# A change to a kernel

A Trainium2 kernel in raw Bass. Each change is traced through the code before it is run; then its result is given, and at the end why.

## The inputs

From the reference program:

~~~python
kernel_name = 'mk_dlrm_tower_d1_rec_r8_c8d6f2'
~~~

The reference program's inputs, by name, type and shape:

~~~text
r_gnn_feature: float32 [1024, 128]
ids: int32 [1024, 33]
tbl_0: float32 [1250, 128]
tbl_1: float32 [1000, 128]
tbl_2: float32 [125000, 128]
tbl_3: float32 [1250, 128]
tbl_4: float32 [1000, 128]
tbl_5: float32 [1250, 128]
tbl_6: float32 [1000, 128]
tbl_7: float32 [1000, 128]
tbl_8: float32 [12500, 128]
tbl_9: float32 [1000, 128]
tbl_10: float32 [1250, 128]
tbl_11: float32 [1000, 128]
tbl_12: float32 [1250, 128]
tbl_13: float32 [1250, 128]
tbl_14: float32 [1250, 128]
tbl_15: float32 [1000, 128]
tbl_16: float32 [1250, 128]
tbl_17: float32 [1250, 128]
tbl_18: float32 [12500, 128]
tbl_19: float32 [1000, 128]
tbl_20: float32 [1250, 128]
tbl_21: float32 [1000, 128]
tbl_22: float32 [1000, 128]
tbl_23: float32 [12500, 128]
tbl_24: float32 [1250, 128]
tbl_25: float32 [1250, 128]
tbl_26: float32 [12500, 128]
tbl_27: float32 [12500, 128]
tbl_28: float32 [1000, 128]
tbl_29: float32 [1000, 128]
tbl_30: float32 [1000, 128]
tbl_31: float32 [12500, 128]
tbl_32: float32 [12500, 128]
W_top1: float32 [384, 512]
b_top1: float32 [512]
W_top2: float32 [512, 256]
b_top2: float32 [256]
W_top3: float32 [256, 1]
L0_rec_attn_W: float32 [128, 128]
L0_rec_attn_b: float32 [128]
~~~

## The kernel

This version passes the check below. Lines that stand in the diff are not repeated here, as marked.

~~~python
import concourse.bass as bass
from concourse import mybir
from contextlib import ExitStack
BATCH, FIELDS, DIM, GNN = 1024, 33, 128, 128
VOCAB = [1250, 1000, 125000, 1250, 1000, 1250, 1000, 1000, 12500, 1000, 1250, 1000, 1250, 1250, 1250, 1000, 1250,
         1250, 12500, 1000, 1250, 1000, 1000, 12500, 1250, 1250, 12500, 12500, 1000, 1000, 1000, 12500, 12500]
HIDDEN1, HIDDEN2 = 512, 256
def dlrm_tower_kernel(nc, gnn_t, ids, tables, w_top1, b_top1, w_top2, b_top2, w_top3, attn_w_t, attn_b, out):
    fp32, fp32r, int32, uint32 = mybir.dt.float32, mybir.dt.float32r, mybir.dt.int32, mybir.dt.uint32
    ALU, ACT, AX = mybir.AluOpType, mybir.ActivationFunctionType, mybir.AxisListType
    P = 128
    TILES = BATCH // P
    SHIFTS = (FIELDS - 1) // 2
    PAIRS = SHIFTS * FIELDS
    HALF = PAIRS // 2
    WRAPPED = FIELDS + SHIFTS
    GROUPS, QUADS = 4, P // 4
    ITERS = QUADS // 2
    ROWS = 2 * GROUPS
    UNITS = ROWS // 2
    FINAL = 16
    FSTEPS = P // FINAL
    CHUNK = FINAL // 2
# ... lines 24 to 34 stand in the diff
        def sb(name, shape, dt=fp32):
            return ctx.enter_context(nc.sbuf_tensor(name, shape, dt))
        def sem(name):
# ... lines 38 to 46 stand in the diff
        zeros = sb("zeros", [P, GROUPS])
        weights = sb("weights", [P, FIELDS * (WRAPPED + 1)])
        weight_parts = sb("weight_parts", [P, FIELDS, PARTS], fp32r)
        weights_t = sb("weights_t", [P, EVEN, P], fp32r)
        field_parts = sb("field_parts", [P, 2, CHUNK, DIM], fp32r)
        weighted = sb("weighted", [P, FINAL, FIELDS])
# ... lines 53 to 58 stand in the diff
        w3 = sb("w3", [P, HIDDEN2 // P])
        b1 = sb("b1", [P, HIDDEN1 // P])
        b2 = sb("b2", [P, HIDDEN2 // P])
        neg_max = sb("neg_max", [P, 2])
# ... lines 63 to 69 stand in the diff
        index_loaded = sem("index_loaded")
        consts_loaded = sem("consts_loaded")
# ... lines 72 to 90 stand in the diff
        softmax_step = sem("softmax_step")
        parts_ready = sem("parts_ready")
        weights_filled = sem("weights_filled")
        weights_copied = sem("weights_copied")
        final_filled = sem("final_filled")
        final_multiplied = sem("final_multiplied")
        final_summed = sem("final_summed")
        ONE = 1
        fields_filled = sem("fields_filled")
        fields_copied = sem("fields_copied")
# ... lines 101 to 125 stand in the diff
                        for part, source in enumerate((raw_scratch, low_scratch, raw_scratch)):
                            src = source[bass.ds(P * T + FINAL * k + CHUNK * c, CHUNK), :, :]
                            dst = field_parts[part * FIELDS:(part + 1) * FIELDS, c, :, :].bitcast(fp32)
                            sp.dma_start(dst, src.rearrange("b j d -> j b d")).then_inc(parts_loaded[c], 16)
# ... lines 130 to 137 stand in the diff
                if has_prev:
                    load_parts(T - 1)
                if has_next:
                    store_rows(T + 1)
            load_index(0)
            sp.dma_start(attn_w[:, :], attn_w_t).then_inc(consts_loaded, 16)
            sp.dma_start(attn_bias[:, :], attn_b).then_inc(consts_loaded, 16)
            sp.dma_start(gnn[:, :], gnn_t).then_inc(consts_loaded, 16)
            sp.dma_start(w1[:, :, :], w_top1.rearrange("(k p) n -> p k n", p=P)).then_inc(tower_loaded, 16)
            sp.dma_start(w2[:, :, :], w_top2.rearrange("(k p) n -> p k n", p=P)).then_inc(tower_loaded, 16)
            sp.dma_start(w3[:, :], w_top3).then_inc(tower_loaded, 16)
            sp.dma_start(b1[:, :], b_top1).then_inc(tower_loaded, 16)
            sp.dma_start(b2[:, :], b_top2).then_inc(tower_loaded, 16)
            store_rows(0)
            tile(0, False, True)
# ... lines 153 to 160 stand in the diff
        def _(pool):
            def gather(T, f):
                if f == 0:
                    wait(pool, index_loaded, 16 * (T + 1))
                    if not (isinstance(T, int) and T == 0):
                        wait_apart(pool, (fields_filled, TGROUPS * T), (raw_stored, 16 * T),
                                   (low_made, LOW_PART_STEPS * T))
# ... lines 168 to 178 stand in the diff
                                      gnn[:, bass.ts(T, P)].rearrange("p (g t) -> p g t", g=GROUPS)
                                      [:, :, bass.ds(t, 1)].rearrange("p g o -> p (g o)")).then_inc(gnn_col_ready, 1)
# ... lines 181 to 193 stand in the diff
            nc.gpsimd.memset(zeros[:, :], 0.0)
            nc.gpsimd.memset(gnn_col[:, :, :, :], 0.0).then_inc(ident_zeroed, 1)
            pool.wait_ge(ident_zeroed, 2)
            nc.gpsimd.affine_select(out=ident[:, :], in_=ident[:, :], compare_op=ALU.not_equal, fill=1.0, base=0,
                                    pattern=[[-1, P]], channel_multiplier=1).then_inc(ident_made, 1)
            pool.wait_ge(consts_loaded, 48)
            tile(0, True)
            with pool.Fori(1, TILES - 1) as T:
                tile(T, True)
            tile(TILES - 1, False)
        @block.vector
        def _(dve):
            def wrap_fields(T):
                dve.wait_ge(fields_copied, TGROUPS * (T + 1))
                f = fields[:, bass.ds(T % 2, 1), :, :].rearrange("p o b f -> p (o b) f")
# ... lines 209 to 257 stand in the diff
                f = fields[:, bass.ds(T % 2, 1), bass.ds(FINAL * k, FINAL), 0:FIELDS].rearrange(
# ... lines 259 to 265 stand in the diff
                                        ALU.add).then_inc(final_summed, 1)
            def tile(T, has_prev, has_next):
# ... lines 268 to 311 stand in the diff
                act.wait_ge(neg_max_ready, T + 1)
                at = weights[:, :].rearrange("p (i w) -> p w i", w=WRAPPED + 1)[:, 1:1 + SHIFTS, :]
                nc.scalar.activation(at.rearrange("p (c k) i -> p c k i", c=2),
                                     scores_psum[:, :, 0:HALF].rearrange("p c (k i) -> p c k i", i=FIELDS),
                                     ACT.Exp, bias=neg_max[:, 1:2], accum_out=total[:, 0:1]).then_inc(exp_done, 1)
            def copy_weights(T, m):
                n = min(4, FIELDS - 4 * m)
                act.wait_ge(weights_filled, TGROUPS * T + m + 1)
                nc.scalar.activation(weights_t[0:PARTS, 4 * m:4 * m + n, :],
                                     side_psum[0:PARTS, m % 2, 0:n * P].rearrange("p (i b) -> p i b", b=P),
                                     ACT.Copy).then_inc(weights_copied, 1)
            def copy_fields(T, m):
                n = min(4, FIELDS - 4 * m)
                act.wait_ge(fields_filled, TGROUPS * T + m + 1)
# ... lines 326 to 417 stand in the diff
                    if not (isinstance(T, int) and T <= 1):
                        pe.wait_ge(final_multiplied, FSTEPS * (T - 1) + ONE)
                    else:
                        wait(pe, fields_copied, TGROUPS * T)
                elif m >= 2:
                    pe.wait_ge(fields_copied, TGROUPS * T + m - 1)
                for f in range(4 * m, min(4 * m + 4, FIELDS)):
                    last = nc.tensor.transpose(side_psum[:, m % 2, (f - 4 * m) * P:(f - 4 * m + 1) * P],
                                               rows[:, f, :], ident[:, :])
                last.then_inc(fields_filled, 1)
            def final(T, k):
                step = FSTEPS * T + k
                pe.wait_ge(weights_copied, TGROUPS * (T + 1))
                pe.wait_ge(final_multiplied, step + ONE)
                for c in range(2):
                    pe.wait_ge(parts_loaded[c], 48 * (step + 1))
                    for b in range(CHUNK):
                        at = weights_t[0:PARTS, :, bass.ds(FINAL * k + CHUNK * c + b, 1)].rearrange("p i o -> p (i o)")
# ... lines 436 to 512 stand in the diff
    from concourse.bass_utils import run_bass_kernel_spmd
    nc = bacc.Bacc("TRN2", target_bir_lowering=False, num_devices=1)
    arrays = {}
    def dram(name, array):
        array = np.ascontiguousarray(array)
        arrays[name] = array
        return nc.dram_tensor(name, array.shape, mybir.dt.from_np(array.dtype), kind="ExternalInput").ap()
    def columns(vector):
        return np.asarray(vector).reshape(-1, 128).T
    out = nc.dram_tensor("out", (BATCH, 1), mybir.dt.float32, kind="ExternalOutput").ap()
    dlrm_tower_kernel(
        nc,
        gnn_t=dram("gnn_t", np.asarray(inputs["r_gnn_feature"]).T),
        ids=dram("ids", inputs["ids"]),
        tables=[dram(f"tbl_{f}", inputs[f"tbl_{f}"]) for f in range(FIELDS)],
        w_top1=dram("w_top1", inputs["W_top1"]),
        b_top1=dram("b_top1", columns(inputs["b_top1"])),
        w_top2=dram("w_top2", inputs["W_top2"]),
        b_top2=dram("b_top2", columns(inputs["b_top2"])),
        w_top3=dram("w_top3", columns(inputs["W_top3"])),
        attn_w_t=dram("attn_w_t", np.asarray(inputs["L0_rec_attn_W"]).T),
        attn_b=dram("attn_b", np.asarray(inputs["L0_rec_attn_b"]).reshape(-1, 1)),
        out=out)
    got = run_bass_kernel_spmd(nc, [arrays], core_ids=[0])
    return got.results[0]["out"]
~~~

## The check

Each version is built for the chip and then run in the instruction-level simulator with its race detector on. The run must end, and the outputs must be finite and agree with the reference within bounds. A version can fail by a data race, a semaphore race, a deadlock, NaN or inf, wrong values, a read of memory that it has not written, or a refusal by the build. The simulator fills memory that was never written with NaN and refuses most reads of bytes that still belong to an earlier tile.

## Change 1, to the kernel above

~~~diff
--- before.py
+++ after.py
@@ -24,11 +24,13 @@
     EVEN = FIELDS + 1
     PARTS = 3 * FIELDS
     TGROUPS = (FIELDS + 3) // 4
-    LOW_PART_STEPS = 4
-    LOW_D = DIM // LOW_PART_STEPS
+    SPLIT = UNITS - 1
+    LOW_PART_STEPS = 3
+    LOW_FIELDS = FIELDS // LOW_PART_STEPS
+    STEP_SLOTS = 8
     U_WEIGHTS, U_FINAL, U_NEXT = 2, 3, 3 + FSTEPS
     GATHERS = FIELDS // U_NEXT
-    assert GATHERS * U_NEXT == FIELDS and U_NEXT + 1 + LOW_PART_STEPS == ITERS
+    assert GATHERS * U_NEXT == FIELDS and U_NEXT + 2 + LOW_PART_STEPS == ITERS
     low_scratch = nc.dram_tensor("low_scratch", (BATCH, FIELDS, DIM), fp32).ap()
     raw_scratch = nc.dram_tensor("raw_scratch", (BATCH, FIELDS, DIM), fp32).ap()
     with ExitStack() as ctx:
@@ -38,9 +40,11 @@
             return ctx.enter_context(nc.semaphore(name))
         index = sb("index", [P, FIELDS], int32)
         rows = sb("rows", [P, FIELDS, DIM])
-        low = sb("low", [P, FIELDS, DIM])
+        low = sb("low", [P, 2, LOW_FIELDS, DIM])
         fields = sb("fields", [P, 2, P, WRAPPED])
         inner = sb("inner", [P, UNITS, 2, PAIRS])
+        inner_high = sb("inner_high", [P, SPLIT, 2, PAIRS], fp32r)
+        inner_low = sb("inner_low", [P, SPLIT, 2, PAIRS], fp32r)
         fm = sb("fm", [P, 2, GROUPS, PAIRS])
         gnn = sb("gnn", [P, BATCH])
         gnn_col = sb("gnn_col", [P, 2, GROUPS, QUADS])
@@ -53,6 +57,8 @@
         attn_out = sb("attn_out", [P, BATCH])
         ident = sb("ident", [P, P])
         attn_w = sb("attn_w", [P, GNN])
+        attn_w_high = sb("attn_w_high", [P, GNN], fp32r)
+        attn_w_low = sb("attn_w_low", [P, GNN], fp32r)
         attn_bias = sb("attn_bias", [P, 1])
         w1 = sb("w1", [P, 3, HIDDEN1])
         w2 = sb("w2", [P, HIDDEN1 // P, HIDDEN2])
@@ -63,7 +69,7 @@
         total = sb("total", [P, 2])
         result = sb("result", [1, BATCH])
         h1 = fields[:, :, :, :].rearrange("p a b f -> p (a b f)")[:, 0:4 * BATCH].rearrange("p (m b) -> p m b", m=4)
-        h2 = low[:, :, :].rearrange("p f d -> p (f d)")[:, 0:2 * BATCH].rearrange("p (m b) -> p m b", m=2)
+        h2 = rows[:, :, :].rearrange("p f d -> p (f d)")[:, 0:2 * BATCH].rearrange("p (m b) -> p m b", m=2)
         main_psum = ctx.enter_context(nc.psum_tensor("main_psum", [P, 2, 2, 512], fp32))
         scores_psum = ctx.enter_context(nc.psum_tensor("scores_psum", [P, 2, 512], fp32))
         side_psum = ctx.enter_context(nc.psum_tensor("side_psum", [P, 2, 512], fp32))
@@ -72,19 +78,24 @@
         tower_loaded = sem("tower_loaded")
         gathered = sem("gathered")
         raw_stored = sem("raw_stored")
-        low_stored = sem("low_stored")
+        low_stored = [sem(f"low_stored{half}") for half in range(2)]
+        LOW_STORES = (2 * 16, 16)
         parts_loaded = [sem(f"parts_loaded{c}") for c in range(2)]
+        last_parts_loaded = [sem(f"last_parts_loaded{c}") for c in range(STEP_SLOTS)]
         stored = sem("stored")
         ident_zeroed = sem("ident_zeroed")
         ident_made = sem("ident_made")
         buffers_cleared = sem("buffers_cleared")
-        products_ready = sem("products_ready")
+        full_ready = sem("full_ready")
+        staged = sem("staged")
+        high_made = sem("high_made")
+        split_ready = sem("split_ready")
+        attn_w_split = sem("attn_w_split")
         main_done = sem("main_done")
         relu_done = sem("relu_done")
         gnn_col_cleared = sem("gnn_col_cleared")
         gnn_col_ready = sem("gnn_col_ready")
-        quad_scored = sem("quad_scored")
-        scores_ready = sem("scores_ready")
+        scored = sem("scored")
         max_ready = sem("max_ready")
         neg_max_ready = sem("neg_max_ready")
         exp_done = sem("exp_done")
@@ -101,25 +112,35 @@
         fields_wrapped = sem("fields_wrapped")
         low_masked = sem("low_masked")
         low_made = sem("low_made")
-        scaled = sem("scaled")
+        w1_summed = sem("w1_summed")
         layer_filled = sem("layer_filled")
         layer_copied = sem("layer_copied")
         waits_passed = sem("waits_passed")
         SOFTMAX_STEPS = 4
+        TOWER_COLUMNS = [slice(0, BATCH // 2), slice(BATCH // 2, BATCH - P), slice(BATCH - P, BATCH)]
+        TOWER_BANKS = (HIDDEN1 + HIDDEN2) // P + 1
+        step_banks = (side_psum, scores_psum)
+        def last_slot(slot):
+            if slot < 2:
+                return field_parts[:, slot, :, :]
+            buffer, at = ((inner_high, slot - 2) if slot < 5 else (inner_low, slot - 5))
+            flat = buffer[:, :, :, :].rearrange("p u r q -> p (u r q)")
+            return flat[:, CHUNK * DIM * at:CHUNK * DIM * (at + 1)].rearrange("p (b d) -> p b d", d=DIM)
         def wait(eng, semaphore, value):
             if not isinstance(value, int) or value > 0:
                 eng.wait_ge(semaphore, value)
         def wait_apart(eng, *waits):
             for semaphore, value in waits:
                 eng.wait_ge(semaphore, value)
-            eng.sem_inc(waits_passed, 1)
+                eng.sem_inc(waits_passed, 1)
         block = ctx.enter_context(nc.Block())
         @block.sync
         def _(sp):
             def load_index(T):
                 sp.dma_start(index[:, :], ids[bass.ts(T, P), :]).then_inc(index_loaded, 16)
             def load_parts(T):
-                wait_apart(sp, (raw_stored, 16 * (T + 1)), (low_stored, 16 * (T + 1)))
+                wait_apart(sp, (raw_stored, 16 * (T + 1)),
+                           *((low_stored[half], LOW_STORES[half] * (T + 1)) for half in range(2)))
                 with sp.Fori(0, FSTEPS) as k:
                     sp.wait_ge(final_filled, FSTEPS * T + k + ONE)
                     for c in range(2):
@@ -130,8 +151,11 @@
             def store_rows(T):
                 sp.wait_ge(gathered, 16 * FIELDS * (T + 1))
                 sp.dma_start(raw_scratch[bass.ts(T, P), :, :], rows[:, :, :]).then_inc(raw_stored, 16)
-                sp.wait_ge(low_made, LOW_PART_STEPS * (T + 1))
-                sp.dma_start(low_scratch[bass.ts(T, P), :, :], low[:, :, :]).then_inc(low_stored, 16)
+                for third in range(LOW_PART_STEPS):
+                    n = LOW_PART_STEPS * T + third
+                    wait_apart(sp, (low_made, n + 1))
+                    dst = low_scratch[bass.ts(T, P), LOW_FIELDS * third:LOW_FIELDS * (third + 1), :]
+                    sp.dma_start(dst, low[:, third % 2, :, :]).then_inc(low_stored[third % 2], 16)
             def tile(T, has_prev, has_next):
                 if has_next:
                     load_index(T + 1)
@@ -153,8 +177,21 @@
             with sp.Fori(1, TILES - 1) as T:
                 tile(T, True, True)
             tile(TILES - 1, True, False)
-            load_parts(TILES - 1)
-            sp.wait_ge(layer_copied, 2 * 7)
+            T = TILES - 1
+            sp.wait_ge(raw_stored, 16 * TILES)
+            for half in range(2):
+                sp.wait_ge(low_stored[half], LOW_STORES[half] * TILES)
+            sp.wait_ge(main_done, BATCH)
+            sp.wait_ge(final_filled, FSTEPS * T + ONE)
+            for chunk in range(2 * FSTEPS):
+                slot = chunk % STEP_SLOTS
+                if chunk >= STEP_SLOTS:
+                    sp.wait_ge(final_filled, FSTEPS * T + (chunk - STEP_SLOTS) // 2 + 1 + ONE)
+                for part, source in enumerate((raw_scratch, low_scratch, raw_scratch)):
+                    src = source[P * T + CHUNK * chunk:P * T + CHUNK * (chunk + 1), :, :]
+                    dst = last_slot(slot)[part * FIELDS:(part + 1) * FIELDS, :, :].bitcast(fp32)
+                    sp.dma_start(dst, src.rearrange("b j d -> j b d")).then_inc(last_parts_loaded[slot], 16)
+            sp.wait_ge(layer_copied, TOWER_BANKS * len(TOWER_COLUMNS))
             sp.dma_start(out.rearrange("b o -> o b"), result[:, :]).then_inc(stored, 16)
             sp.wait_ge(stored, 16)
         @block.gpsimd
@@ -168,11 +205,11 @@
                 nc.gpsimd.indirect_dma_start(
                     out=rows[:, f, :], out_offset=None, in_=tables[f],
                     in_offset=bass.IndirectOffsetOnAxis(ap=index[:, f:f + 1], axis=0)).then_inc(gathered, 16)
-            def set_column(T, t, s, first):
-                q = QUADS * T + t
+            def set_column(T, u, s, first=False):
+                t = 2 * u + s
                 before = QUADS - 2 + s if first else t - 2
-                if not isinstance(q, int) or q > 1:
-                    wait_apart(pool, (quad_scored, q - 1))
+                if not first or s == 0 and not (isinstance(T, int) and T == 0):
+                    wait_apart(pool, (scored, ITERS * T + (0 if first else u)))
                 nc.gpsimd.tensor_copy(gnn_col[:, s, :, bass.ds(before, 1)].rearrange("p g o -> p (g o)"),
                                       zeros[:, :]).then_inc(gnn_col_cleared, 1)
                 nc.gpsimd.tensor_copy(gnn_col[:, s, :, bass.ds(t, 1)].rearrange("p g o -> p (g o)"),
@@ -181,13 +218,13 @@
             def tile(T, has_next):
                 for u in range(U_NEXT):
                     for s in range(2):
-                        set_column(T, 2 * u + s, s, u == 0)
+                        set_column(T, u, s, u == 0)
                     if has_next:
                         for f in range(GATHERS * u, GATHERS * (u + 1)):
                             gather(T + 1, f)
                 with pool.Fori(U_NEXT, ITERS) as u:
                     for s in range(2):
-                        set_column(T, 2 * u + s, s, False)
+                        set_column(T, u, s)
             for f in range(FIELDS):
                 gather(0, f)
             nc.gpsimd.memset(ident[:, :], 0.0).then_inc(ident_zeroed, 1)
@@ -209,49 +246,73 @@
                 nc.vector.tensor_copy(f[:, :, FIELDS:WRAPPED], f[:, :, 0:SHIFTS]).then_inc(fields_wrapped, 1)
                 dve.wait_ge(fields_wrapped, T + 1)
             def product(T, u, n):
-                w = UNITS * ITERS * T + UNITS * u + n
                 t = 2 * u + n // 2
-                wait(dve, main_done, 2 * (w - UNITS + 1))
+                it = ITERS * T + u
+                if not (isinstance(it, int) and it == 0):
+                    if n == 0:
+                        dve.wait_ge(main_done, ROWS * (it - 1) + 2)
+                    else:
+                        dve.wait_ge(split_ready, SPLIT * (it - 1) + n)
                 start = (T % 2) * (P * WRAPPED) + (GROUPS // 2 * (n % 2) * QUADS + t) * WRAPPED
                 row = 2 * P * WRAPPED
                 left = bass.AP(fields, start, [[row, P], [QUADS * WRAPPED, 2], [0, SHIFTS], [1, FIELDS]])
                 right = bass.AP(fields, start + 1, [[row, P], [QUADS * WRAPPED, 2], [1, SHIFTS], [1, FIELDS]])
                 nc.vector.tensor_tensor(inner[:, n, :, :].rearrange("p r (k i) -> p r k i", k=SHIFTS), left, right,
-                                        ALU.mult).then_inc(products_ready, 1)
-            def iteration(T, u, step=None):
-                for n in range(UNITS):
-                    product(T, u, n)
-                    if n == 1 and step is not None:
-                        final(T - 1, step)
-            def make_low(T, quarter):
-                d = bass.ds(LOW_D * quarter, LOW_D)
-                n = LOW_PART_STEPS * T + quarter
-                nc.vector.tensor_scalar(low[:, :, d].bitcast(uint32), rows[:, :, d].bitcast(uint32), 0xFFFFF000,
-                                        None, ALU.bitwise_and).then_inc(low_masked, 1)
+                                        ALU.mult).then_inc(staged if n else full_ready, 1)
+            def remainder(T, u, n):
+                it = ITERS * T + u
+                dve.wait_ge(high_made, SPLIT * it + n)
+                nc.vector.tensor_tensor(inner_low[:, n - 1, :, :], inner[:, n, :, :],
+                                        inner_high[:, n - 1, :, :].bitcast(fp32), ALU.subtract).then_inc(split_ready, 1)
+            def iteration(T, u, between=()):
+                between = list(between) + [None] * 3
+                product(T, u, 0)
+                product(T, u, 1)
+                if between[0]:
+                    between[0]()
+                product(T, u, 2)
+                remainder(T, u, 1)
+                if between[1]:
+                    between[1]()
+                product(T, u, 3)
+                remainder(T, u, 2)
+                if between[2]:
+                    between[2]()
+                remainder(T, u, 3)
+            def make_low(T, third):
+                n = LOW_PART_STEPS * T + third
+                part = rows[:, LOW_FIELDS * third:LOW_FIELDS * (third + 1), :]
+                to = low[:, third % 2, :, :]
+                wait(dve, low_stored[third % 2], LOW_STORES[third % 2] * T + (16 if third == 2 else 0))
+                nc.vector.tensor_scalar(to.bitcast(uint32), part.bitcast(uint32), 0xFFFFF000, None,
+                                        ALU.bitwise_and).then_inc(low_masked, 1)
                 dve.wait_ge(low_masked, n + 1)
-                nc.vector.tensor_tensor(low[:, :, d], rows[:, :, d], low[:, :, d], ALU.subtract).then_inc(low_made, 1)
-            def softmax(T):
-                square = weights[:, 0:FIELDS * WRAPPED].rearrange("p (i j) -> p i j", j=WRAPPED)
-                dve.wait_ge(scores_ready, T + 1)
+                nc.vector.tensor_tensor(to, part, to, ALU.subtract).then_inc(low_made, 1)
+            square = weights[:, 0:FIELDS * WRAPPED].rearrange("p (i j) -> p i j", j=WRAPPED)
+            def softmax_max(T):
+                dve.wait_ge(scored, ITERS * (T + 1))
                 nc.vector.tensor_reduce(neg_max[:, 0:1], scores_psum[:, :, 0:HALF], AX.XY, ALU.max).then_inc(max_ready, 1)
                 dve.wait_ge(max_ready, T + 1)
                 nc.vector.tensor_scalar(neg_max[:, 1:2], neg_max[:, 0:1], -1.0, None, ALU.mult).then_inc(neg_max_ready, 1)
+            def softmax_norm(T):
                 dve.wait_ge(exp_done, T + 1)
                 nc.vector.reciprocal(total[:, 1:2], total[:, 0:1]).then_inc(softmax_step, 1)
                 dve.wait_ge(softmax_step, SOFTMAX_STEPS * T + 1)
                 nc.vector.tensor_scalar(weights[:, 0:FIELDS * WRAPPED], weights[:, 0:FIELDS * WRAPPED], total[:, 1:2],
-                                        None, ALU.mult).then_inc(softmax_step, 1)
+                                        100.0, ALU.mult, ALU.mult).then_inc(softmax_step, 1)
                 dve.wait_ge(softmax_step, SOFTMAX_STEPS * T + 2)
                 nc.vector.tensor_copy(square[:, SHIFTS + 1:FIELDS, 0:SHIFTS],
                                       square[:, SHIFTS + 1:FIELDS, FIELDS:WRAPPED]).then_inc(softmax_step, 1)
+            def softmax_high(T):
                 dve.wait_ge(softmax_step, SOFTMAX_STEPS * T + 3)
                 nc.vector.tensor_copy(
                     weight_parts[:, :, 0:2 * FIELDS].rearrange("p i (c j) -> p i c j", c=2),
                     square[:, :, None, 0:FIELDS].to_broadcast([P, FIELDS, 2, FIELDS])).then_inc(softmax_step, 1)
+            def softmax_low(T):
                 dve.wait_ge(softmax_step, SOFTMAX_STEPS * T + 4)
                 nc.vector.tensor_tensor(weight_parts[:, :, 2 * FIELDS:PARTS], square[:, :, 0:FIELDS],
                                         weight_parts[:, :, 0:FIELDS].bitcast(fp32), ALU.subtract).then_inc(parts_ready, 1)
-            def final(T, k):
+            def final(T, k, banks=side_psum):
                 step = FSTEPS * T + k
                 dve.wait_ge(final_filled, step + 1 + ONE)
                 dve.wait_ge(final_summed, step + ONE)
@@ -259,7 +320,7 @@
                     "p o (c b) f -> p (o c) b f", c=2)
                 nc.vector.tensor_tensor(
                     weighted[:, :, :].rearrange("p (c b) f -> p c b f", c=2),
-                    side_psum[:, :, 0:CHUNK * EVEN].rearrange("p c (b f) -> p c b f", f=EVEN)[:, :, :, 0:FIELDS],
+                    banks[:, :, 0:CHUNK * EVEN].rearrange("p c (b f) -> p c b f", f=EVEN)[:, :, :, 0:FIELDS],
                     f, ALU.mult).then_inc(final_multiplied, 1)
                 dve.wait_ge(final_multiplied, step + 1 + ONE)
                 nc.vector.tensor_reduce(attn_out[:, bass.ds(P * T + FINAL * k, FINAL)], weighted[:, :, :], AX.X,
@@ -268,44 +329,54 @@
                 wrap_fields(T)
                 iteration(T, 0)
                 if has_prev:
-                    softmax(T - 1)
-                with dve.Fori(1, U_FINAL + 1) as u:
+                    softmax_max(T - 1)
+                    iteration(T, 1, (lambda: softmax_norm(T - 1), lambda: softmax_high(T - 1),
+                                     lambda: softmax_low(T - 1)))
+                else:
+                    iteration(T, 1)
+                with dve.Fori(2, U_FINAL + 1) as u:
                     iteration(T, u)
                 with dve.Fori(U_FINAL + 1, U_NEXT + 1) as u:
-                    iteration(T, u, u - (U_FINAL + 1) if has_prev else None)
+                    iteration(T, u, (lambda: final(T - 1, u - (U_FINAL + 1)),) if has_prev else ())
                 if has_prev:
                     wait_apart(dve, (weights_filled, TGROUPS * T))
                 if has_next:
-                    wait_apart(dve, (gathered, 16 * FIELDS * (T + 2)),
-                               (low_stored, 16 * (T + 1)))
-                with dve.Fori(U_NEXT + 1, ITERS) as u:
-                    iteration(T, u)
-                    if has_next:
-                        make_low(T + 1, u - (U_NEXT + 1))
+                    wait_apart(dve, (gathered, 16 * FIELDS * (T + 2)))
+                iteration(T, U_NEXT + 1)
+                for third in range(LOW_PART_STEPS):
+                    iteration(T, U_NEXT + 2 + third, (lambda: make_low(T + 1, third),) if has_next else ())
             dve.sem_inc(final_multiplied, ONE)
             dve.sem_inc(final_summed, ONE)
             nc.vector.memset(weights[:, :], 0.0)
             nc.vector.memset(weights_t[:, :, :].bitcast(fp32), 0.0).then_inc(buffers_cleared, 1)
+            dve.wait_ge(consts_loaded, 48)
+            nc.vector.tensor_copy(attn_w_high[:, :], attn_w[:, :]).then_inc(attn_w_split, 1)
+            dve.wait_ge(attn_w_split, 1)
+            nc.vector.tensor_tensor(attn_w_low[:, :], attn_w[:, :], attn_w_high[:, :].bitcast(fp32),
+                                    ALU.subtract).then_inc(attn_w_split, 1)
+            dve.wait_ge(tower_loaded, 80)
+            nc.vector.tensor_tensor(w1[:, 0, :], w1[:, 0, :], w1[:, 2, :], ALU.add).then_inc(w1_summed, 1)
             dve.wait_ge(gathered, 16 * FIELDS)
-            for quarter in range(LOW_PART_STEPS):
-                make_low(0, quarter)
+            for third in range(LOW_PART_STEPS):
+                make_low(0, third)
             tile(0, False, True)
             with dve.Fori(1, TILES - 1) as T:
                 tile(T, True, True)
             tile(TILES - 1, True, False)
-            softmax(TILES - 1)
-            with dve.Fori(0, FSTEPS) as k:
-                final(TILES - 1, k)
-            dve.wait_ge(final_summed, FSTEPS * TILES + ONE)
-            nc.vector.tensor_scalar(attn_out[:, :], attn_out[:, :], 100.0, None, ALU.mult).then_inc(scaled, 1)
+            softmax_max(TILES - 1)
+            softmax_norm(TILES - 1)
+            softmax_high(TILES - 1)
+            softmax_low(TILES - 1)
+            for k in range(FSTEPS):
+                final(TILES - 1, k, step_banks[k % 2])
         @block.scalar
         def _(act):
             def relu(T, u, b):
                 n = P * T + ROWS * u + b
                 s, g = b // GROUPS, b % GROUPS
                 act.wait_ge(main_done, n + 1)
-                if g == 0:
-                    wait(act, quad_scored, QUADS * T + 2 * u + s - 1)
+                if b == 0:
+                    wait(act, scored, ITERS * T + u)
                 nc.scalar.activation(fm[:, s, g, :].rearrange("p (c h) -> p c h", c=2), main_psum[:, b % 2, :, 0:HALF],
                                      ACT.Relu, bias=attn_bias[:, 0:1]).then_inc(relu_done, 1)
             def exponentials(T):
@@ -326,92 +397,117 @@
                 f = fields[:, bass.ds(T % 2, 1), :, 4 * m:4 * m + n].rearrange("p o b f -> p f (o b)")
                 nc.scalar.activation(f, side_psum[:, m % 2, 0:n * P].rearrange("p (f b) -> p f b", b=P),
                                      ACT.Copy).then_inc(fields_copied, 1)
-            def iteration(T, u, also=None, tile_of=None):
+            def high(T, u, n):
+                it = ITERS * T + u
+                act.wait_ge(staged, SPLIT * it + n)
+                if not (isinstance(it, int) and it == 0):
+                    act.wait_ge(main_done, ROWS * (it - 1) + 2 * (n + 1))
+                nc.scalar.activation(inner_high[:, n - 1, :, :], inner[:, n, :, :], ACT.Copy).then_inc(high_made, 1)
+            def iteration(T, u, also=None, last=False):
                 for b in range(ROWS):
+                    n = b // 2 + 3
+                    if b % 2 == 0 and n % UNITS != 0:
+                        if n < UNITS:
+                            high(T, u, n)
+                        elif not last:
+                            high(T, u + 1, n - UNITS)
                     relu(T, u, b)
                     if also:
-                        also(tile_of, b)
+                        also(b)
                 if also:
-                    also(tile_of, ROWS)
+                    also(ROWS)
             def tile(T, has_prev, has_next):
-                for b in range(ROWS):
-                    relu(T, 0, b)
-                    if b == GROUPS and has_prev:
+                def after_scores(b):
+                    if b == 2:
                         exponentials(T - 1)
+                iteration(T, 0, after_scores if has_prev else None)
                 iteration(T, 1)
-                iteration(T, U_WEIGHTS, copy_weights if has_prev else None, T - 1)
+                iteration(T, U_WEIGHTS, (lambda m: copy_weights(T - 1, m)) if has_prev else None)
                 with act.Fori(U_FINAL, U_NEXT) as u:
                     iteration(T, u)
                 if has_prev:
                     act.wait_ge(final_multiplied, FSTEPS * T + ONE)
-                if has_next:
-                    iteration(T, U_NEXT, copy_fields, T + 1)
-                else:
-                    iteration(T, U_NEXT)
-                with act.Fori(U_NEXT + 1, ITERS) as u:
+                iteration(T, U_NEXT, (lambda m: copy_fields(T + 1, m)) if has_next else None)
+                with act.Fori(U_NEXT + 1, ITERS - 1) as u:
                     iteration(T, u)
+                iteration(T, ITERS - 1, last=not has_next)
+            def tower(part, bank):
+                cols = TOWER_COLUMNS[part]
+                width = cols.stop - cols.start
+                jobs = [(h1[:, m, cols], b1[:, m:m + 1]) for m in range(HIDDEN1 // P)]
+                jobs += [(h2[:, m, cols], b2[:, m:m + 1]) for m in range(HIDDEN2 // P)]
+                for to, bias in jobs:
+                    act.wait_ge(layer_filled, bank + 1)
+                    nc.scalar.activation(to, main_psum[:, bank % 2, 0, 0:width], ACT.Relu,
+                                         bias=bias).then_inc(layer_copied, 1)
+                    bank += 1
+                act.wait_ge(layer_filled, bank + 1)
+                nc.scalar.activation(result[0:1, cols], main_psum[0:1, bank % 2, 0, 0:width],
+                                     ACT.Copy).then_inc(layer_copied, 1)
+                return bank + 1
             for m in range(TGROUPS):
                 copy_fields(0, m)
             act.wait_ge(consts_loaded, 48)
             act.wait_ge(buffers_cleared, 1)
+            high(0, 0, 1)
+            high(0, 0, 2)
             tile(0, False, True)
             with act.Fori(1, TILES - 1) as T:
                 tile(T, True, True)
             tile(TILES - 1, True, False)
             exponentials(TILES - 1)
+            act.wait_ge(tower_loaded, 80)
+            bank = tower(0, 0)
             for m in range(TGROUPS):
                 copy_weights(TILES - 1, m)
-            act.wait_ge(tower_loaded, 80)
-            n = 0
-            for half in range(2):
-                cols = slice(512 * half, 512 * half + 512)
-                for m in range(HIDDEN1 // P):
-                    act.wait_ge(layer_filled, n + 1)
-                    nc.scalar.activation(h1[:, m, cols], main_psum[:, n % 2, 0, :], ACT.Relu,
-                                         bias=b1[:, m:m + 1]).then_inc(layer_copied, 1)
-                    n += 1
-                for m in range(HIDDEN2 // P):
-                    act.wait_ge(layer_filled, n + 1)
-                    nc.scalar.activation(h2[:, m, cols], main_psum[:, n % 2, 0, :], ACT.Relu,
-                                         bias=b2[:, m:m + 1]).then_inc(layer_copied, 1)
-                    n += 1
-                act.wait_ge(layer_filled, n + 1)
-                nc.scalar.activation(result[0:1, cols], main_psum[0:1, n % 2, 0, :], ACT.Copy).then_inc(layer_copied, 1)
-                n += 1
+            bank = tower(1, bank)
+            tower(2, bank)
         @block.tensor
         def _(pe):
             def main(T, u, b):
                 n = P * T + ROWS * u + b
-                if b % 2 == 0:
-                    pe.wait_ge(products_ready, UNITS * ITERS * T + UNITS * u + b // 2 + 1)
+                unit, row = b // 2, b % 2
+                if row == 0:
+                    it = ITERS * T + u
+                    if unit == 0:
+                        pe.wait_ge(full_ready, it + 1)
+                    else:
+                        pe.wait_ge(split_ready, SPLIT * it + unit)
                 wait(pe, relu_done, n - 1)
                 for c in range(2):
-                    last = nc.tensor.matmul(main_psum[:, b % 2, c, 0:HALF], attn_w[:, :],
-                                            inner[:, b // 2, b % 2, c * HALF:(c + 1) * HALF], start=True, stop=True)
+                    half = slice(c * HALF, (c + 1) * HALF)
+                    if unit == 0:
+                        passes = [(attn_w, inner[:, 0, row, half])]
+                    else:
+                        high, low_ = inner_high[:, unit - 1, row, half], inner_low[:, unit - 1, row, half]
+                        passes = [(attn_w_high, high), (attn_w_low, high), (attn_w_high, low_)]
+                    for i, (w, x) in enumerate(passes):
+                        last = nc.tensor.matmul(main_psum[:, b % 2, c, 0:HALF], w[:, :], x, start=i == 0,
+                                                stop=i == len(passes) - 1)
                 last.then_inc(main_done, 1)
-            def score(T, t, s, start=False, stop=False):
-                q = QUADS * T + t
-                pe.wait_ge(relu_done, GROUPS * (q + 1))
-                pe.wait_ge(gnn_col_ready, q + 1)
+            def score(T, u, start=False, stop=False):
+                it = ITERS * T + u
+                pe.wait_ge(relu_done, ROWS * (it + 1))
+                pe.wait_ge(gnn_col_ready, 2 * (it + 1))
                 if start:
                     wait(pe, exp_done, T)
-                for c in range(2):
-                    for g in range(GROUPS):
-                        last = nc.tensor.matmul(scores_psum[QUADS * g:QUADS * (g + 1), c, 0:HALF], gnn_col[:, s, g, :],
-                                                fm[:, s, g, c * HALF:(c + 1) * HALF], start=start, stop=stop)
-                last.then_inc(quad_scored, 1)
+                for s in range(2):
+                    for c in range(2):
+                        for g in range(GROUPS):
+                            last = nc.tensor.matmul(
+                                scores_psum[QUADS * g:QUADS * (g + 1), c, 0:HALF], gnn_col[:, s, g, :],
+                                fm[:, s, g, c * HALF:(c + 1) * HALF], start=start and s == 0, stop=stop and s == 1)
+                last.then_inc(scored, 1)
             def transpose_weights(T, m):
                 if m == 0:
                     pe.wait_ge(parts_ready, T + 1)
-                    pe.wait_ge(fields_copied, TGROUPS * min_tile(T + 2))
+                    pe.wait_ge(fields_copied, TGROUPS * (TILES if isinstance(T, int) else T + 2))
                 elif m >= 2:
                     pe.wait_ge(weights_copied, TGROUPS * T + m - 1)
                 for i in range(4 * m, min(4 * m + 4, FIELDS)):
                     last = nc.tensor.transpose(side_psum[0:PARTS, m % 2, (i - 4 * m) * P:(i - 4 * m + 1) * P],
                                                weight_parts[:, i, :].bitcast(fp32), ident[:, :])
                 last.then_inc(weights_filled, 1)
-            def min_tile(T):
-                return min(T, TILES) if isinstance(T, int) else T
             def transpose_fields(T, m):
                 if m == 0:
                     pe.wait_ge(gathered, 16 * FIELDS * (T + 1))
@@ -436,77 +532,86 @@
                         last = nc.tensor.matmul(side_psum[:, c, EVEN * b:EVEN * (b + 1)],
                                                 field_parts[0:PARTS, c, b, :], at, start=True, stop=True)
                 last.then_inc(final_filled, 1)
-            def iteration(T, u, also=None, tile_of=None, step=None):
+            def last_final(k):
+                step = FSTEPS * (TILES - 1) + k
+                pe.wait_ge(final_multiplied, step - 1 + ONE)
+                for c in range(2):
+                    chunk = 2 * k + c
+                    pe.wait_ge(last_parts_loaded[chunk % STEP_SLOTS], 48 * (chunk // STEP_SLOTS + 1))
+                    for b in range(CHUNK):
+                        last = nc.tensor.matmul(step_banks[k % 2][:, c, EVEN * b:EVEN * (b + 1)],
+                                                last_slot(chunk % STEP_SLOTS)[0:PARTS, b, :],
+                                                weights_t[0:PARTS, :, CHUNK * chunk + b], start=True, stop=True)
+                last.then_inc(final_filled, 1)
+            def iteration(T, u, also=None, step=None):
                 for b in range(ROWS):
                     main(T, u, b)
-                    if b % GROUPS == 1:
-                        s = b // GROUPS
-                        score(T, 2 * u + s - 1, 1 - s)
+                    if b == 0:
+                        score(T, u - 1, start=isinstance(u, int) and u == 1)
                     if also:
-                        also(tile_of, b)
+                        also(b)
                     if b == GROUPS and step is not None:
                         final(T - 1, step)
                 if also:
-                    also(tile_of, ROWS)
+                    also(ROWS)
             def tile(T, has_prev, has_next):
                 for b in range(ROWS):
                     main(T, 0, b)
-                    if b == 1 and has_prev:
-                        last_quad(T - 1)
-                    if b == GROUPS + 1:
-                        score(T, 0, 0, start=True)
+                    if b == 0 and has_prev:
+                        score(T - 1, ITERS - 1, stop=True)
                 iteration(T, 1)
-                iteration(T, U_WEIGHTS, transpose_weights if has_prev else None, T - 1)
+                iteration(T, U_WEIGHTS, (lambda m: transpose_weights(T - 1, m)) if has_prev else None)
                 with pe.Fori(U_FINAL, U_NEXT) as u:
                     iteration(T, u, step=u - U_FINAL if has_prev else None)
-                iteration(T, U_NEXT, transpose_fields if has_next else None, T + 1)
+                iteration(T, U_NEXT, (lambda m: transpose_fields(T + 1, m)) if has_next else None)
                 with pe.Fori(U_NEXT + 1, ITERS) as u:
                     iteration(T, u)
-            def last_quad(T):
-                score(T, QUADS - 1, 1, stop=True)
-                pe.wait_ge(quad_scored, QUADS * (T + 1))
-                nc.tensor.nop().then_inc(scores_ready, 1)
             pe.sem_inc(final_filled, ONE)
             pe.wait_ge(ident_made, 1)
             for m in range(TGROUPS):
                 transpose_fields(0, m)
             pe.wait_ge(consts_loaded, 48)
+            pe.wait_ge(attn_w_split, 2)
             tile(0, False, True)
             with pe.Fori(1, TILES - 1) as T:
                 tile(T, True, True)
             tile(TILES - 1, True, False)
-            last_quad(TILES - 1)
+            score(TILES - 1, ITERS - 1, stop=True)
+            def tower(part, bank):
+                cols = TOWER_COLUMNS[part]
+                width = cols.stop - cols.start
+                layers = [[(w1[:, 0, m * P:(m + 1) * P], gnn[:, cols]), (w1[:, 1, m * P:(m + 1) * P], attn_out[:, cols])]
+                          for m in range(HIDDEN1 // P)]
+                layers += [[(w2[:, k, m * P:(m + 1) * P], h1[:, k, cols]) for k in range(HIDDEN1 // P)]
+                           for m in range(HIDDEN2 // P)]
+                layers += [[(w3[:, k:k + 1], h2[:, k, cols]) for k in range(HIDDEN2 // P)]]
+                for job, terms in enumerate(layers):
+                    if job in (HIDDEN1 // P, HIDDEN1 // P + HIDDEN2 // P):
+                        pe.wait_ge(layer_copied, bank)
+                    else:
+                        wait(pe, layer_copied, bank - 1)
+                    outputs = 1 if job == len(layers) - 1 else P
+                    for i, (w, x) in enumerate(terms):
+                        last = nc.tensor.matmul(main_psum[0:outputs, bank % 2, 0, 0:width], w, x, start=i == 0,
+                                                stop=i == len(terms) - 1)
+                    last.then_inc(layer_filled, 1)
+                    bank += 1
+                return bank
+            pe.wait_ge(tower_loaded, 80)
+            pe.wait_ge(w1_summed, 1)
+            pe.wait_ge(relu_done, BATCH)
+            pe.wait_ge(final_summed, FSTEPS * (TILES - 1) + ONE)
+            bank = tower(0, 0)
             for m in range(TGROUPS):
                 transpose_weights(TILES - 1, m)
-            with pe.Fori(0, FSTEPS) as k:
-                final(TILES - 1, k)
-            pe.wait_ge(tower_loaded, 80)
-            pe.wait_ge(scaled, 1)
-            n = 0
-            features = (gnn, attn_out, gnn)
-            for half in range(2):
-                cols = slice(512 * half, 512 * half + 512)
-                for m in range(HIDDEN1 // P):
-                    wait(pe, layer_copied, n - 1)
-                    for k, feature in enumerate(features):
-                        last = nc.tensor.matmul(main_psum[:, n % 2, 0, :], w1[:, k, m * P:(m + 1) * P],
-                                                feature[:, cols], start=k == 0, stop=k == 2)
-                    last.then_inc(layer_filled, 1)
-                    n += 1
-                pe.wait_ge(layer_copied, n)
-                for m in range(HIDDEN2 // P):
-                    wait(pe, layer_copied, n - 1)
-                    for k in range(HIDDEN1 // P):
-                        last = nc.tensor.matmul(main_psum[:, n % 2, 0, :], w2[:, k, m * P:(m + 1) * P],
-                                                h1[:, k, cols], start=k == 0, stop=k == HIDDEN1 // P - 1)
-                    last.then_inc(layer_filled, 1)
-                    n += 1
-                pe.wait_ge(layer_copied, n)
-                for k in range(HIDDEN2 // P):
-                    last = nc.tensor.matmul(main_psum[0:1, n % 2, 0, :], w3[:, k:k + 1], h2[:, k, cols],
-                                            start=k == 0, stop=k == HIDDEN2 // P - 1)
-                last.then_inc(layer_filled, 1)
-                n += 1
+            pe.wait_ge(weights_copied, TGROUPS * TILES)
+            for k in range(FSTEPS // 2):
+                last_final(k)
+            bank = tower(1, bank)
+            for k in range(FSTEPS // 2, FSTEPS):
+                last_final(k)
+            pe.wait_ge(final_summed, FSTEPS * TILES + ONE)
+            tower(2, bank)
 def kernel(**inputs):
     import numpy as np
     import concourse.bacc as bacc
~~~

### Trace

1. The diff in order.
   - Constants: SPLIT=3, LOW_PART_STEPS=3, LOW_FIELDS=11, STEP_SLOTS=8.
   - `low` shrinks to two halves. `inner_high`, `inner_low`, `attn_w_high` and `attn_w_low` are added. `h2` moves from `low` to `rows`.
   - `low_stored` becomes two semaphores. `last_parts_loaded[8]`, `full_ready`, `staged`, `high_made`, `split_ready`, `scored` and `w1_summed` are new.
   - `wait_apart` increments after each wait. SP stores thirds and gets an unrolled tail into eight slots.
   - Pool waits on `scored`. DVE splits products and softmax and applies the 100 scale early. ACT makes the high parts.
   - PE does three passes for units 1..3, scores once per iteration, and runs the tower in three column parts mixed with the last finals.

2. Space per partition, in bytes.
   - index 132, rows 16896, low 11264, fields 50176, inner 16896, two split buffers 25344, fm 16896: 137604.
   - gnn 4096, gnn_col 1024, zeros 16, weights 6600, weight_parts 13068, weights_t 17408, field_parts 8192, weighted 2112, attn_out 4096: 194216.
   - ident and three attn_w tensors 2048, bias 4, w1 6144, w2 4096, w3/b1/b2 32, neg_max and total 16, result 4096: 210652.
   - The Trainium skill's SBUF page gives about 208 KiB usable. It fits with about 2,000 to spare.
   - Slots: 3*1024=3072 elements against 6*528=3168 in each split buffer, so they stay inside.

3. Split chain. ACT order per iteration: b=0 gives n=3, b=2 gives 4 (skipped), b=4 gives `high(T,u+1,1)`, b=6 gives `high(T,u+1,2)`. With the two initial highs the order is 1,2,3 per iteration, matching `SPLIT * it + n`. Overwrites:
   - `inner[:, n>0]` waits `split_ready` 3(it-1)+n, after both ACT and DVE have read it.
   - `inner_high[n-1]` waits `main_done` 8(it-1)+2(n+1), the last PE read of that unit.
   - `inner_low` is covered through `high_made`, since ACT passed that same `main_done` wait.
   - At it=0 there is no earlier reader. Every new fp32r operand of `main` is written as fp32r before use.

4. Can that chain lock? At DVE iteration 4, `final(T-1,0)` sits between products 1 and 2. It needs PE's final after main(3,4), which needs `relu_done` for rows 0..2 of iteration 3. ACT's `high(T,4,2)` comes only at b=6 there, after those relus. At iteration 11 the final comes from PE iteration 10, in time for ACT's wait before U_NEXT. At a tile start, exponentials follow relu 2, while DVE's maximum needs only the score issued after main(T,0,0). No cycle appears.

5. Scores. Iteration 1 issues score 0 with start, iteration 15 issues score 14, and the next tile or the tail issues score 15: 16 per tile. Start applies only at s=0, once for each bank c and quadrant g, so no group clears another's bits. `relu` b=0 waits `scored >= 16T+u`, so fm is free. Pool's clear waits the same count, and on first use 16T. `exp_done >= T` guards the restart. These close.

6. Low thirds. Half 0 gets 32 per tile and half 1 gets 16. Third 2 waits 32T+16, so third 0 has left half 0, and the next tile waits 32(T+1). No two stores on one semaphore are in flight across a deciding wait. Gathers wait `raw_stored` 16T and `low_made` 3T before overwriting rows.

7. Tail finals.
   - SP waits `main_done >= 1024` (8*128 mains) and `final_filled >= 57` before filling slots. For chunk 8 it waits 58, after last_final(0). PE's waits are 48, then 96.
   - `last_final(2)` waits `final_multiplied >= 58`, so side_psum has been read. `scores_psum` at k=1 comes after `parts_ready` 8, which follows the exponential.
   - Chunk indices 2k+c match the old columns.

8. Values. `w1[:,0]` takes in `w1[:,2]` because both multiplied gnn. PE waits `w1_summed`. The 100 factor moves into the softmax weights, and the attention output is linear in them. Tower counts are 7 banks times 3 parts = 21. Tower(0) and tower(1) read attn_out columns 0..895, complete at `final_summed >= 57`.

9. Aliases of the early tower. `h1` takes elements 0..4095 of `fields`, inside buffer 0 (6272 elements). Tile 7's finals read buffer 1, and tile 6's finals are behind `final_summed >= 57`. That closes.

10. `h2 = rows[...]` takes the first 2048 of 4224 elements. Who still reads rows of tile 7?
   - The PE transposes and `make_low(7, ...)` are done before the last products.
   - The third reader is `sp.dma_start(raw_scratch[...], rows[:, :, :]).then_inc(raw_stored, 16)` in `store_rows(7)`, which brings `raw_stored` to 128.
   - Search for a wait on 128: the gather of tile 7 waits 112. `load_parts(6)` waits 16*7=112. The only wait for 128 is SP's tail `sp.wait_ge(raw_stored, 16 * TILES)`.

11. Does that tail wait reach the first `h2` write? ACT writes h2 in `tower(0, 0)` behind `layer_filled`. PE's tower(0) waits `tower_loaded`, `w1_summed`, `relu_done >= 1024` and `final_summed >= 57`. None follows SP's tail wait, whose loads feed only `last_final`, issued after tower(0). The old code ran the whole tower behind `scaled`, hence behind `load_parts(7)` and its `raw_stored` wait; that cover is gone.

12. Could a later DMA on the SP queue stand in? Part loads for tile 6, and low stores that DVE waited for, were issued after the raw store. The Trainium skill's DMA page says completion is not FIFO per issuing engine, and only a DMA's own full semaphore count orders it. So the raw store's read of rows and ACT's h2 write have no ordering edge. In time the store is issued a whole tile earlier, so values would very likely be right; only a checker of ordering would object.

13. Forecast: build, progress and values look sound. The one fault is the unordered read of `rows` by the last raw store against the `h2` writes of the first tower part. It is missing on every schedule as an edge, though the accesses lie far apart in time. If the detector credits same-queue order, the version passes; the printed waits point to a data race.

Verdict before the run: it fails with a data race (chance of passing: 46 in 100).

### Result

The version passed the check.

## Why change 1 passed

A near version failed with a semaphore race:

~~~text
SemaphoreRace: DVE (I-1204) waits for semaphore $105 low_stored >= 16, which can be met by SP (I-65) (incremented it to 16) and also by SP (I-68) (incremented it to 32): on hardware the wait may pass after either.
~~~

From that version to this one:

~~~diff
--- before.py
+++ after.py
@@ -79,5 +79,6 @@
         gathered = sem("gathered")
         raw_stored = sem("raw_stored")
-        low_stored = sem("low_stored")
+        low_stored = [sem(f"low_stored{half}") for half in range(2)]
+        LOW_STORES = (2 * 16, 16)
         parts_loaded = [sem(f"parts_loaded{c}") for c in range(2)]
         last_parts_loaded = [sem(f"last_parts_loaded{c}") for c in range(STEP_SLOTS)]
@@ -139,5 +140,6 @@
                 sp.dma_start(index[:, :], ids[bass.ts(T, P), :]).then_inc(index_loaded, 16)
             def load_parts(T):
-                wait_apart(sp, (raw_stored, 16 * (T + 1)), (low_stored, 16 * LOW_PART_STEPS * (T + 1)))
+                wait_apart(sp, (raw_stored, 16 * (T + 1)),
+                           *((low_stored[half], LOW_STORES[half] * (T + 1)) for half in range(2)))
                 with sp.Fori(0, FSTEPS) as k:
                     sp.wait_ge(final_filled, FSTEPS * T + k + ONE)
@@ -154,5 +156,5 @@
                     wait_apart(sp, (low_made, n + 1))
                     dst = low_scratch[bass.ts(T, P), LOW_FIELDS * third:LOW_FIELDS * (third + 1), :]
-                    sp.dma_start(dst, low[:, third % 2, :, :]).then_inc(low_stored, 16)
+                    sp.dma_start(dst, low[:, third % 2, :, :]).then_inc(low_stored[third % 2], 16)
             def tile(T, has_prev, has_next):
                 if has_next:
@@ -178,5 +180,6 @@
             T = TILES - 1
             sp.wait_ge(raw_stored, 16 * TILES)
-            sp.wait_ge(low_stored, 16 * LOW_PART_STEPS * TILES)
+            for half in range(2):
+                sp.wait_ge(low_stored[half], LOW_STORES[half] * TILES)
             sp.wait_ge(main_done, BATCH)
             sp.wait_ge(final_filled, FSTEPS * T + ONE)
@@ -281,9 +284,5 @@
                 part = rows[:, LOW_FIELDS * third:LOW_FIELDS * (third + 1), :]
                 to = low[:, third % 2, :, :]
-                if third == 0:
-                    if not (isinstance(T, int) and T == 0):
-                        dve.wait_ge(low_stored, 16 * LOW_PART_STEPS * T)
-                elif third == 2:
-                    dve.wait_ge(low_stored, 16 * (n - 1))
+                wait(dve, low_stored[third % 2], LOW_STORES[third % 2] * T + (16 if third == 2 else 0))
                 nc.vector.tensor_scalar(to.bitcast(uint32), part.bitcast(uint32), 0xFFFFF000, None,
                                         ALU.bitwise_and).then_inc(low_masked, 1)
~~~

The easiest place to break was reuse of the two halves of `low`. Thirds 0 and 2 share half 0; third 1 uses half 1. The near version kept one `low_stored`. Its `make_low(0, 2)` waited `16 * (n - 1)` = 16, meaning the store of third 0. SP may issue the store of third 1 before third 0's lands, since it waits only for `low_made`. This fits the message: SP (I-65) reaches 16, SP (I-68) reaches 32, and either may release DVE (I-1204). DVE could then overwrite half 0 while third 0 is still being read.

Here `low_stored[third % 2]` separates them. Third 2 waits `32*T + 16` on semaphore 0. The next store on that semaphore needs `low_made` from third 2, so it follows that wait. Third 0 of the next tile waits `32*(T+1)`; third 1 waits `16*T` on semaphore 1. Each wait has one set of increments that can meet it. The rule comes from the message, and the Trainium skill's DMA page agrees: completion is not FIFO per issuing engine.

The `h2` alias on `rows` also passed. The likely cover is SP queue order. The low store of third 0 of tile 7, which `make_low(7, 2)` waits on, and tile 6's part loads are issued after the raw store of `store_rows(7)`, and `final_summed >= 57` follows both. No run isolates this.

The trace in hindsight. Steps 12 and 13 went wrong. Step 12 named the later loads on the SP queue, then dismissed them; step 13 called the edge "missing on every schedule". The printed chain exists: SP's `store_rows(7)` is issued, then `load_parts(6)`; PE's `final` waits `parts_loaded`; DVE's `final` raises `final_summed` to 57; PE's `tower(0, 0)` waits for it before any `h2` write. Step 13 left open whether the detector credits this chain, yet forecast a race. The pass shows only that it reported nothing there, not which rule it applied.

On the chip the part loads alone would not cover the raw store: by that page's rule for k, the 128-partition raw store uses 16 engines and a 33-row part load 11. But the low store of third 0 of tile 7 also has 128 partitions, so it uses all 16, and it is issued on the same queue after the raw store. `make_low(7, 2)` waits for its full count (`32*7 + 16`) before `final_summed` can reach 57. The same page says that each engine's increment lands only after every earlier write from that engine. So step 12 was also wrong that only a DMA's own count orders it and that there is no ordering edge: it named these low stores and did not follow them. This was not run on a chip. The passing version still has this alias.

Step 6 reached the right result for the halves but did not say why a single semaphore would be ambiguous. The space sum of 210652 bytes and the counts of steps 3, 5 and 7 hold on recount.

To carry over. When one DMA store of a buffer is split into several with reused halves, check for each intermediate wait whether another store in flight can also supply its count; a semaphore per half with the reuse wait ahead of the next store closes it. Where only queue order covers an aliased read, treat a race forecast as uncertain and keep the chip question separate.
